# Cross-attention rewritten to compute scores with the context rows on partitions, with the softmax statistics, the step schedule and the buffer pools adapted

A Trainium2 kernel in Tile, reviewed for correctness before it was run.

## The reference

~~~python
import numpy as np
import jax
import jax.numpy as jnp
def _softmax(x, axis=-1):
    return jax.nn.softmax(x, axis=axis)
def _gelu(x):
    return jax.nn.gelu(x, approximate=True)
def _silu(x):
    return jax.nn.silu(x)
def _sigmoid(x):
    return jax.nn.sigmoid(x)
def _layernorm(x, axis=-1, eps=1e-05):
    m = jnp.mean(x, axis=axis, keepdims=True)
    v = jnp.var(x, axis=axis, keepdims=True)
    return (x - m) / jnp.sqrt(v + eps)
def _scatter_add(tgt, idx, src, axis=0):
    return tgt.at[idx].add(src)
def _segment_sum(src, seg, n):
    return jax.ops.segment_sum(src, seg, n)
kernel_name = 'mk_perceiver_d1_seqx_r2_31ae89'
def setup_inputs(seed: int=0):
    np.random.seed(seed)
    _w = jnp.asarray
    def _rec_inputs():
        import jax
        import jax.numpy as jnp
        _rk = jax.random.key(seed)
        x = -0.0003929 + 0.9999 * jax.random.normal(jax.random.fold_in(_rk, 1), (16, 128, 512), jnp.float32)
        _lenS = 128 - jax.random.randint(jax.random.fold_in(_rk, 7), (16,), 0, max(1, 128 // 4) + 1, jnp.int32)
        _lenS2 = 2048 - jax.random.randint(jax.random.fold_in(_rk, 8), (16,), 0, max(1, 2048 // 4) + 1, jnp.int32)
        _ctx_1024P = jax.random.normal(jax.random.fold_in(_rk, 11), (16, 16, 512), jnp.float32)
        _ctx_1024c = jax.random.dirichlet(jax.random.fold_in(_rk, 511), 0.3 * jnp.ones((16,), jnp.float32), (16, 2048))
        _ctx_1024t = jnp.einsum('bsk,bkd->bsd', _ctx_1024c, _ctx_1024P)
        _ctx_1024t = _ctx_1024t * jax.lax.rsqrt(jnp.mean(jnp.square(_ctx_1024t)) + 1e-12) * 0.953939
        ctx_1024 = 4.13588e-05 + 0.999923 * (_ctx_1024t + 0.3 * jax.random.normal(jax.random.fold_in(_rk, 611), (16, 2048, 512), jnp.float32))
        return (x, ctx_1024)
    x, ctx_1024 = _rec_inputs()
    def _L0_xattn_setup():
        import jax, jax.numpy as jnp
        import numpy as np
        key = jax.random.key(seed)
        k1, k2 = jax.random.split(key)
        B, L, V, D = (8, 1024, 512, 512)
        hidden_states = jax.random.normal(k1, (B, L, D), dtype=jnp.float32)
        visual_hidden_state = jax.random.normal(k2, (B, V, D), dtype=jnp.float32)
        return {'hidden_states': hidden_states, 'visual_hidden_state': visual_hidden_state}
    _L0_xattn_all = _L0_xattn_setup()
    _L0_xattn_in = {k: v for k, v in _L0_xattn_all.items() if k in ()}
    del _L0_xattn_all
    def _L0_attn_setup():
        import jax, jax.numpy as jnp
        import numpy as np
        import math
        B, T, C = (2, 1024, 512)
        H, L = (16, 64)
        DH = C // H
        DHE = DH // 2
        THETA = 10000.0
        def _rope_cache(t, dim):
            inv_freq = 1.0 / THETA ** (jnp.arange(0, dim, 2, dtype=jnp.float32) / dim)
            freqs = jnp.arange(t, dtype=jnp.float32)[:, None] * inv_freq[None, :]
            emb = jnp.concatenate((freqs, freqs), axis=-1)
            return (jnp.cos(emb), jnp.sin(emb))
        def _apply_rope(x, cos, sin):
            x1 = x[..., 0::2]
            x2 = x[..., 1::2]
            rot = jnp.stack((-x2, x1), axis=-1).reshape(x.shape)
            return x * cos[None, None] + rot * sin[None, None]
        key = jax.random.key(seed)
        ks = jax.random.split(key, 10)
        s = 0.02
        return {'x': jax.random.normal(ks[0], (B, T, C), jnp.float32), 'Wq_down': jax.random.normal(ks[1], (C, H * L), jnp.float32) * s, 'Wk_down': jax.random.normal(ks[2], (C, H * L), jnp.float32) * s, 'Wv_down': jax.random.normal(ks[3], (C, H * L), jnp.float32) * s, 'Wq_up_c': jax.random.normal(ks[4], (L, DHE), jnp.float32) * s, 'Wq_up_e': jax.random.normal(ks[5], (L, DHE), jnp.float32) * s, 'Wk_up_c': jax.random.normal(ks[6], (L, DHE), jnp.float32) * s, 'Wk_up_e': jax.random.normal(ks[7], (L, DHE), jnp.float32) * s, 'Wv_up': jax.random.normal(ks[8], (L, DH), jnp.float32) * s, 'Wc': jax.random.normal(ks[9], (C, C), jnp.float32) * s}
    _L0_attn_all = _L0_attn_setup()
    _L0_attn_in = {k: v for k, v in _L0_attn_all.items() if k in ('Wq_down', 'Wk_down', 'Wv_down', 'Wq_up_c', 'Wq_up_e', 'Wk_up_c', 'Wk_up_e', 'Wv_up', 'Wc')}
    del _L0_attn_all
    def _L0_ffn_setup():
        import jax, jax.numpy as jnp
        import numpy as np
        B, L, H = (8, 1024, 512)
        E, K, R = (8, 2, 64)
        def _gates(cls_tok, Wr):
            logits = cls_tok @ Wr.T
            top_vals, top_idx = jax.lax.top_k(logits, K)
            neg_inf = jnp.full_like(logits, -jnp.inf)
            rows = jnp.arange(logits.shape[0])[:, None]
            masked = neg_inf.at[rows, top_idx].set(top_vals)
            return jax.nn.softmax(masked, axis=-1)
        key = jax.random.key(seed)
        k1, k2, k3, k4 = jax.random.split(key, 4)
        x = jax.random.normal(k1, (B, L, H), dtype=jnp.float32)
        Wr = jax.random.normal(k2, (E, H), dtype=jnp.float32) * (1.0 / np.sqrt(H))
        A = jax.random.normal(k3, (E, R, H), dtype=jnp.float32) * (1.0 / np.sqrt(H))
        Bw = jax.random.normal(k4, (E, H, R), dtype=jnp.float32) * (1.0 / np.sqrt(R))
        return {'x': x, 'Wr': Wr, 'A': A, 'Bw': Bw}
    _L0_ffn_all = _L0_ffn_setup()
    _L0_ffn_in = {k: v for k, v in _L0_ffn_all.items() if k in ('Wr', 'A', 'Bw')}
    del _L0_ffn_all
    return {'x': x, 'ctx_1024': ctx_1024, 'L0_attn_Wq_down': _L0_attn_in['Wq_down'], 'L0_attn_Wk_down': _L0_attn_in['Wk_down'], 'L0_attn_Wv_down': _L0_attn_in['Wv_down'], 'L0_attn_Wq_up_c': _L0_attn_in['Wq_up_c'], 'L0_attn_Wq_up_e': _L0_attn_in['Wq_up_e'], 'L0_attn_Wk_up_c': _L0_attn_in['Wk_up_c'], 'L0_attn_Wk_up_e': _L0_attn_in['Wk_up_e'], 'L0_attn_Wv_up': _L0_attn_in['Wv_up'], 'L0_attn_Wc': _L0_attn_in['Wc'], 'L0_ffn_Wr': _L0_ffn_in['Wr'], 'L0_ffn_A': _L0_ffn_in['A'], 'L0_ffn_Bw': _L0_ffn_in['Bw']}
def reference(x, ctx_1024, L0_attn_Wq_down, L0_attn_Wk_down, L0_attn_Wv_down, L0_attn_Wq_up_c, L0_attn_Wq_up_e, L0_attn_Wk_up_c, L0_attn_Wk_up_e, L0_attn_Wv_up, L0_attn_Wc, L0_ffn_Wr, L0_ffn_A, L0_ffn_Bw):
    import jax
    import jax.numpy as jnp
    def _L0_xattn_ref(hidden_states, visual_hidden_state):
        import jax, jax.numpy as jnp
        import numpy as np
        scores = jnp.einsum('bld,bvd->blv', hidden_states, visual_hidden_state)
        probs = jax.nn.softmax(scores, axis=-1)
        return jnp.einsum('blv,bvd->bld', probs, visual_hidden_state)
    def _L0_attn_ref(x, Wq_down, Wk_down, Wv_down, Wq_up_c, Wq_up_e, Wk_up_c, Wk_up_e, Wv_up, Wc):
        import jax, jax.numpy as jnp
        import numpy as np
        import math
        B, T, C = (2, 1024, 512)
        H, L = (16, 64)
        DH = C // H
        DHE = DH // 2
        THETA = 10000.0
        def _rope_cache(t, dim):
            inv_freq = 1.0 / THETA ** (jnp.arange(0, dim, 2, dtype=jnp.float32) / dim)
            freqs = jnp.arange(t, dtype=jnp.float32)[:, None] * inv_freq[None, :]
            emb = jnp.concatenate((freqs, freqs), axis=-1)
            return (jnp.cos(emb), jnp.sin(emb))
        def _apply_rope(x, cos, sin):
            x1 = x[..., 0::2]
            x2 = x[..., 1::2]
            rot = jnp.stack((-x2, x1), axis=-1).reshape(x.shape)
            return x * cos[None, None] + rot * sin[None, None]
        b, t, c = x.shape
        q_lat = (x @ Wq_down).reshape(b, t, H, L)
        k_lat = (x @ Wk_down).reshape(b, t, H, L)
        v_lat = (x @ Wv_down).reshape(b, t, H, L)
        q_c = jnp.einsum('bthl,ld->bhtd', q_lat, Wq_up_c)
        q_e = jnp.einsum('bthl,ld->bhtd', q_lat, Wq_up_e)
        k_c = jnp.einsum('bthl,ld->bhtd', k_lat, Wk_up_c)
        k_e = jnp.einsum('bthl,ld->bhtd', k_lat, Wk_up_e)
        v = jnp.einsum('bthl,ld->bhtd', v_lat, Wv_up)
        cos, sin = _rope_cache(t, DHE)
        q = jnp.concatenate([q_c, _apply_rope(q_e, cos, sin)], axis=-1)
        k = jnp.concatenate([k_c, _apply_rope(k_e, cos, sin)], axis=-1)
        scale = 1.0 / math.sqrt(DH)
        scores = jnp.einsum('bhqd,bhkd->bhqk', q, k) * scale
        causal = jnp.tril(jnp.ones((t, t), dtype=bool))
        scores = jnp.where(causal[None, None], scores, -jnp.inf)
        att = jax.nn.softmax(scores, axis=-1)
        y = jnp.einsum('bhqk,bhkd->bhqd', att, v)
        y = y.transpose(0, 2, 1, 3).reshape(b, t, c)
        return y @ Wc
    def _L0_ffn_ref(x, Wr, A, Bw):
        import jax, jax.numpy as jnp
        import numpy as np
        B, L, H = (8, 1024, 512)
        E, K, R = (8, 2, 64)
        def _gates(cls_tok, Wr):
            logits = cls_tok @ Wr.T
            top_vals, top_idx = jax.lax.top_k(logits, K)
            neg_inf = jnp.full_like(logits, -jnp.inf)
            rows = jnp.arange(logits.shape[0])[:, None]
            masked = neg_inf.at[rows, top_idx].set(top_vals)
            return jax.nn.softmax(masked, axis=-1)
        gates = _gates(x[:, 0, :], Wr)
        mid = jnp.einsum('blh,erh->belr', x, A)
        expert_out = jnp.einsum('belr,ehr->belh', mid, Bw)
        weighted = jnp.einsum('be,belh->blh', gates, expert_out)
        return x + weighted
    x = x + _L0_xattn_ref(_layernorm(x, axis=-1), ctx_1024)
    x = x + _L0_attn_ref(_layernorm(x, axis=-1), L0_attn_Wq_down, L0_attn_Wk_down, L0_attn_Wv_down, L0_attn_Wq_up_c, L0_attn_Wq_up_e, L0_attn_Wk_up_c, L0_attn_Wk_up_e, L0_attn_Wv_up, L0_attn_Wc)
    x = x + _L0_ffn_ref(_layernorm(x, axis=-1), L0_ffn_Wr, L0_ffn_A, L0_ffn_Bw)
    return x
_drawn_inputs = setup_inputs
def setup_inputs(seed=0):
    import zlib
    import numpy as np
    out = dict(_drawn_inputs(seed))
    spreads = {}
    factors = {'L0_attn_Wq_down': 8.0,
     'L0_attn_Wk_down': 8.0,
     'L0_attn_Wv_down': 8.0,
     'L0_attn_Wq_up_c': 8.0,
     'L0_attn_Wq_up_e': 8.0,
     'L0_attn_Wk_up_c': 8.0,
     'L0_attn_Wk_up_e': 8.0,
     'L0_attn_Wc': 8.0}
    for name, (base, spread) in spreads.items():
        noise = np.random.default_rng([zlib.crc32(name.encode()), seed]).standard_normal(out[name].shape)
        drawn = base * np.exp(spread * noise) if base else spread * noise
        out[name] = jnp.asarray(drawn.astype(out[name].dtype))
    for name, factor in factors.items():
        out[name] = (out[name] * factor).astype(out[name].dtype)
    return out
~~~

## The kernel before

This version passed the check below.

~~~python
import math
from contextlib import ExitStack
import numpy as np
import concourse.bass as bass
import concourse.tile as tile
from concourse import bacc, mybir
from concourse._compat import with_exitstack
from concourse.bass_utils import run_bass_kernel_spmd
F32 = mybir.dt.float32
I32 = mybir.dt.int32
U32 = mybir.dt.uint32
AF = mybir.ActivationFunctionType
ALU = mybir.AluOpType
AX = mybir.AxisListType
PSUM = bass.MemoryType.PSUM
P = 128
B, S, V, D = 16, 128, 2048, 512
H, L, DH = 16, 64, 32
DE = DH // 2
E, R = 8, 64
KC = D // P
VC = V // 512
HC = H // 4
TOP = 2
EPS = 1e-5
SCALE = 1.0 / math.sqrt(DH)
NEG = -1e30
C_ID, C_MASK, C_COS, C_SIN, C_BLK = 0, 128, 256, 384, 512
C_ONE, C_TWO, C_ONER, C_TWOR, C_RANK, C_P = 514, 515, 516, 517, 518, 519
C_N = 520
PARTNERS = [i ^ 1 for i in range(DH)]
def constants():
    c = np.zeros((P, C_N), np.float32)
    c[:, C_ID : C_ID + P] = np.eye(P)
    c[:, C_MASK : C_MASK + P] = np.where(np.tril(np.ones((S, S), bool)), 0.0, NEG)
    inv = (1.0 / np.float32(10000.0) ** (np.arange(0, DE, 2, dtype=np.float32) / DE)).astype(np.float32)
    freqs = np.arange(S, dtype=np.float32)[:, None] * inv[None, :]
    emb = np.concatenate((freqs, freqs), axis=-1)
    cos, sin = np.ones((DH, S), np.float32), np.zeros((DH, S), np.float32)
    cos[DE:] = np.cos(emb).T
    sin[DE:] = np.sin(emb).T * np.tile(np.array([-1.0, 1.0], np.float32), DE // 2)[:, None]
    c[:, C_COS : C_COS + S] = np.tile(cos, (4, 1))
    c[:, C_SIN : C_SIN + S] = np.tile(sin, (4, 1))
    c[:, C_BLK : C_BLK + 2] = np.arange(P)[:, None] // 32 % 2 == np.arange(2)[None, :]
    at = np.arange(P)
    c[:, C_ONE], c[:, C_TWO] = at < R, at >= R
    c[:, C_ONER], c[:, C_TWOR] = R * (at < R), R * (at >= R)
    c[:, C_RANK], c[:, C_P] = at % R, at
    return c
@with_exitstack
def perceiver_block(ctx: ExitStack, tc: tile.TileContext, io: dict, out: bass.AP):
    nc = tc.nc
    const = ctx.enter_context(tc.tile_pool(name="const", bufs=1))
    p1 = ctx.enter_context(tc.tile_pool(name="p1", bufs=1))
    p2 = ctx.enter_context(tc.tile_pool(name="p2", bufs=2))
    p3 = ctx.enter_context(tc.tile_pool(name="p3", bufs=3))
    p4 = ctx.enter_context(tc.tile_pool(name="p4", bufs=4))
    p5 = ctx.enter_context(tc.tile_pool(name="p5", bufs=5))
    ps_tr = ctx.enter_context(tc.tile_pool(name="ps_tr", bufs=3, space=PSUM))
    ps_sc = ctx.enter_context(tc.tile_pool(name="ps_sc", bufs=2, space=PSUM))
    ps_acc = ctx.enter_context(tc.tile_pool(name="ps_acc", bufs=3, space=PSUM))
    cst = const.tile([P, C_N], F32, name="cst")
    nc.gpsimd.dma_start(cst, io["consts"])
    ident = cst[:, C_ID : C_ID + P]
    ones = const.tile([P, P], F32, name="ones")
    nc.gpsimd.memset(ones, 1.0)
    mhalf = const.tile([P, 1], F32, name="mhalf")
    nc.gpsimd.memset(mhalf, -0.5)
    def matmul(*args, **kwargs):
        tc.keep_in_program_order(nc.tensor.matmul(*args, **kwargs))
    def transpose(*args):
        tc.keep_in_program_order(nc.tensor.transpose(*args))
    written = True
    def load(*args):
        dma = nc.sync.dma_start(*args)
        if written:
            tc.keep_in_program_order(dma)
    def bank(pool, tag, name):
        return pool.tile([P, 512], F32, tag=tag, name=name)
    def column(at):
        return cst[:, at : at + 1]
    def layernorm(src, name, n=P, tag="h"):
        stats = p2.tile([P, 6], F32, tag="stats", name=f"st_{name}")[:n]
        nc.vector.bn_stats(stats, src)
        mv = p2.tile([P, 2], F32, tag="mv", name=f"mv_{name}")[:n]
        nc.vector.bn_aggr(mv, stats)
        rstd = p2.tile([P, 1], F32, tag="rstd", name=f"rs_{name}")[:n]
        nc.gpsimd.tensor_scalar_add(rstd, mv[:, 1:2], EPS)
        nc.gpsimd.tensor_tensor(rstd, rstd, mhalf[:n], ALU.pow)
        h = (p2 if tag == "h" else p1).tile([P, D], F32, tag=tag, name=f"{tag}_{name}")[:n]
        nc.vector.tensor_scalar(h, src, mv[:, 0:1], rstd, ALU.subtract, ALU.mult)
        return h
    def transposed(src, dst, name, at=(0, 1, 2, 3)):
        tr = bank(ps_tr, "tr", f"tr_{name}")
        for c, i in enumerate(at):
            transpose(tr[:, c * P : (c + 1) * P], src[:, i * P : (i + 1) * P], ident)
        nc.scalar.copy(dst, tr.rearrange("p (c t) -> p c t", c=4))
    def turn(src, at, name):
        t = p5.tile([P, 4, P], F32, tag="pT", name=f"pT_{name}")
        transposed(src, t, f"p_{name}", at)
        return t
    w = {}
    def load_weight(n, tag="ctxT"):
        down[n] = []
        for g in range(2):
            t = p4.tile([P, 4, D], F32, tag=tag, name=f"down_{n}_{g}")
            load(
                t, io[f"W{n}_downT"][g * 512 : (g + 1) * 512].rearrange("(a p) c -> p a c", p=P)
            )
            down[n].append(t)
    up = const.tile([P, 3, DH], F32, name="up")
    down = {}
    def fold_products(i, n, g):
        banks = [bank(ps_acc, "acc", f"fold_{n}_{g}_{j}") for j in range(2)]
        for a in range(4):
            for j, ps in enumerate(banks):
                rows = slice(j * L, (j + 1) * L)
                matmul(
                    ps[a * DH : (a + 1) * DH, :], up[rows, i, :], down[n][g][rows, a, :],
                    start=True, stop=True,
                )
        folded = []
        for j, ps in enumerate(banks):
            t = p5.tile([P, D], F32, tag="pT", name=f"folded_{n}_{g}_{j}")
            (nc.vector.tensor_copy if j else nc.scalar.copy)(t, ps)
            folded.append(t)
        return folded
    def fold_turned(n, g, folded):
        if n not in w:
            w[n] = const.tile([P, KC, D], F32, name=f"w_{n}")
        by_head = w[n].rearrange("p c (g a j e) -> p c g a j e", g=2, a=4, j=2)
        for j, t in enumerate(folded):
            tr = bank(ps_tr, "tr", f"tr_fold_{n}_{g}_{j}")
            for c in range(KC):
                transpose(tr[:, c * P : (c + 1) * P], t[:, c * P : (c + 1) * P], ident)
            (nc.vector.tensor_copy if j else nc.scalar.copy)(
                by_head[:, :, g, :, j, :], tr.rearrange("p (c a e) -> p c a e", c=KC, a=4)
            )
    xs, turned_cts, cts = {}, {}, {}
    scores, firsts, values, lasts, routes = {}, {}, {}, {}, {}
    def load_x(b):
        xs[b] = p3.tile([P, D], F32, tag="x", name=f"x_{b}")
        load(xs[b], io["x"][b])
    def load_turned(b, vs=range(VC)):
        for v in vs:
            t = p4.tile([P, KC, 512], F32, tag="ctxT", name=f"ctxT_{b}_{v}")
            load(t, io["ctxT"][b, v])
            turned_cts.setdefault(b, []).append(t)
    def load_ctx(b, vs=range(VC)):
        for v in vs:
            t = p4.tile([P, 4, D], F32, tag="ctx", name=f"ctx_{b}_{v}")
            load(
                t, io["ctx"][b, v * 512 : (v + 1) * 512].rearrange("(p j) d -> p j d", j=4)
            )
            cts.setdefault(b, []).append(t)
    def score(b):
        h = layernorm(xs[b], f"1_{b}")
        yield
        hT = p2.tile([P, KC, S], F32, tag="hT1", name=f"hT1_{b}")
        transposed(h, hT, f"1_{b}")
        yield
        sc = p2.tile([P, V], F32, tag="sc", name=f"sc_{b}")
        mx = p2.tile([P, VC], F32, tag="mx", name=f"mx_{b}")
        for v, ct in enumerate(turned_cts.pop(b)):
            ps = bank(ps_sc, "sc", f"psc_{b}_{v}")
            for c in range(KC):
                matmul(ps, hT[:, c, :], ct[:, c, :], start=(c == 0), stop=(c == KC - 1))
            nc.vector.tensor_scalar(
                sc[:, v * 512 : (v + 1) * 512], ps, 1.0, None, ALU.mult, ALU.max,
                accum_out=mx[:, v : v + 1],
            )
            if v < VC - 1:
                yield
        nm = p2.tile([P, 1], F32, tag="nm", name=f"nm_{b}")
        nc.vector.tensor_reduce(nm, mx, AX.X, ALU.max, negate=True)
        den = p2.tile([P, 1], F32, tag="den", name=f"den_{b}")
        nc.scalar.activation(sc, sc, AF.Exp, bias=nm, accum_out=den)
        rden = p2.tile([P, 1], F32, tag="rden", name=f"rden_{b}")
        nc.vector.reciprocal(rden, den)
        scores[b] = (sc, rden)
        yield
    def attend(b):
        sc, rden = scores.pop(b)
        acc = bank(ps_acc, "acc", f"av_{b}")
        turned = [turn(sc, range(4 * i, 4 * i + 4), f"{b}_{i}") for i in range(2)]
        yield
        for v, ct in enumerate(cts.pop(b)):
            now = turned.pop(0)
            for j in range(4):
                matmul(
                    acc, now[:, j, :], ct[:, j, :],
                    start=(v == 0 and j == 0), stop=(v == VC - 1 and j == 3),
                )
            if v + 2 < VC:
                turned.append(turn(sc, range(4 * (v + 2), 4 * (v + 2) + 4), f"{b}_{v + 2}"))
            if v < VC - 1:
                yield
        x1 = p2.tile([P, D], F32, tag="x1", name=f"x1_{b}")
        nc.vector.scalar_tensor_tensor(x1, acc, rden, xs.pop(b), ALU.mult, ALU.add)
        firsts[b] = (x1, layernorm(x1, f"2_{b}"))
        yield
    def inner(b):
        x1, h = firsts.pop(b)
        hT = p1.tile([P, KC, S], F32, tag="hT2", name=f"hT2_{b}")
        transposed(h, hT, f"2_{b}")
        yield
        heads_first = {}
        for n in ("q", "k"):
            ps = bank(ps_acc, "acc", f"{n}_{b}")
            for m in range(HC):
                for c in range(KC):
                    matmul(
                        ps[:, m * P : (m + 1) * P], w[n][:, c, m * P : (m + 1) * P], hT[:, c, :],
                        start=(c == 0), stop=(c == KC - 1),
                    )
            partner = p1.tile([P, HC, S], F32, tag=f"{n}P", name=f"{n}P_{b}")
            nc.vector.stream_shuffle(partner.rearrange("p c t -> p (c t)"), ps, PARTNERS)
            t = p1.tile([P, HC, S], F32, tag=f"{n}T", name=f"{n}T_{b}")
            nc.vector.tensor_tensor(
                t, ps.rearrange("p (c t) -> p c t", c=HC),
                cst[:, None, C_COS : C_COS + S].to_broadcast([P, HC, S]), ALU.mult,
            )
            nc.gpsimd.tensor_tensor(
                partner, partner, cst[:, None, C_SIN : C_SIN + S].to_broadcast([P, HC, S]), ALU.mult
            )
            nc.vector.tensor_tensor(t, t, partner, ALU.add)
            heads_first[n] = t
            yield
        qT, kT = heads_first["q"], heads_first["k"]
        vv = p2.tile([P, D], F32, tag="vv", name=f"vv_{b}")
        ps = bank(ps_acc, "acc", f"v_{b}")
        for c in range(KC):
            matmul(ps, hT[:, c, :], w["v"][:, c, :], start=(c == 0), stop=(c == KC - 1))
        nc.scalar.copy(vv, ps)
        values[b] = (x1, vv)
        yield
        att = p1.tile([P, H, S], F32, tag="att", name=f"att_{b}")
        nmx = p2.tile([P, H], F32, tag="nmx", name=f"nmx_{b}")
        sm = p2.tile([P, H], F32, tag="sm", name=f"sm_{b}")
        rsm = p2.tile([P, H], F32, tag="rsm", name=f"rsm_{b}")
        kbs = []
        for c in range(HC):
            kb = p4.tile([P, 2, S], F32, tag="kb", name=f"kb_{b}_{c}")
            nc.vector.tensor_tensor(
                kb,
                kT[:, c : c + 1, :].to_broadcast([P, 2, S]),
                cst[:, C_BLK : C_BLK + 2, None].to_broadcast([P, 2, S]),
                ALU.mult,
            )
            kbs.append(kb)
        pss = [
            bank(pool, tag, f"pss_{b}_{tag}_{half}")
            for pool, tag in ((ps_sc, "sc"), (ps_acc, "acc")) for half in range(2)
        ]
        for c, kb in enumerate(kbs):
            for half in range(2):
                of = slice(half * 2 * DH, (half + 1) * 2 * DH)
                matmul(
                    pss[c // 2 * 2 + half][:, c % 2 * 2 * S : (c % 2 + 1) * 2 * S],
                    qT[of, c, :], kb[of].rearrange("p h t -> p (h t)"),
                    start=True, stop=True,
                )
        for group, ps in enumerate(pss):
            hs = slice(4 * group, 4 * group + 4)
            nc.vector.tensor_tensor(
                att[:, hs, :],
                ps.rearrange("p (h t) -> p h t", h=4),
                cst[:, None, C_MASK : C_MASK + S].to_broadcast([P, 4, S]),
                ALU.add,
            )
            nc.vector.tensor_reduce(nmx[:, hs], att[:, hs, :], AX.X, ALU.max)
            nc.vector.tensor_scalar_mul(nmx[:, hs], nmx[:, hs], -SCALE)
            for i in range(hs.start, hs.stop):
                nc.scalar.activation(
                    att[:, i, :], att[:, i, :], AF.Exp,
                    bias=nmx[:, i : i + 1], scale=SCALE, accum_out=sm[:, i : i + 1],
                )
            nc.vector.reciprocal(rsm[:, hs], sm[:, hs])
            nc.vector.tensor_tensor(
                att[:, hs, :], att[:, hs, :], rsm[:, hs, None].to_broadcast([P, 4, S]), ALU.mult
            )
        yield
        flat = att.rearrange("p h t -> p (h t)")
        def heads(c):
            first = c // 2 * 8 + c % 2 * 2
            return first, first + 1, first + 4, first + 5
        now = [turn(flat, heads(c), f"a_{b}_{c}") for c in range(HC)]
        yield
        acc = bank(ps_acc, "acc", f"y_{b}")
        for c in range(HC):
            for j in range(4):
                at = c * P + j * DH
                matmul(
                    acc[j * DH : (j + 1) * DH, c * P : (c + 1) * P],
                    vv[:, at : at + DH], now[c][:, j, :], start=True, stop=True,
                )
        yT = p1.tile([P, HC, S], F32, tag="yT", name=f"yT_{b}")
        nc.scalar.copy(yT, acc.rearrange("p (c t) -> p c t", c=HC))
        yield
        acc = bank(ps_acc, "acc", f"o_{b}")
        for c in range(HC):
            matmul(acc, yT[:, c, :], w["c"][:, c, :], start=(c == 0), stop=(c == HC - 1))
        x2 = p2.tile([P, D], F32, tag="x2", name=f"x2_{b}")
        nc.vector.tensor_tensor(x2, acc, x1, ALU.add)
        lasts[b] = (x2, layernorm(x2, f"3_{b}"))
        yield
    def small(b, n, tag, dtype=F32):
        return p2.tile([P, n], dtype, tag=f"g_{tag}", name=f"g_{tag}_{b}")
    def shares(b, first):
        share, part = small(b, E * KC, "share"), small(b, E, "part")
        share = share.rearrange("p (e c) -> p e c", e=E)
        nc.vector.tensor_tensor(
            share,
            w["r"].rearrange("p c e -> p e c"),
            first[:, None, :].to_broadcast([P, E, KC]),
            ALU.mult,
        )
        nc.vector.tensor_reduce(part, share, AX.X, ALU.add)
        return part
    def route(b, part):
        lg = bank(ps_tr, "tr", f"lg_{b}")
        matmul(lg[:, :E], ones, part, start=True, stop=True)
        z, top, best = small(b, E, "z"), small(b, 8, "top"), small(b, 8, "best", U32)
        nc.vector.tensor_copy(z, lg[:, :E])
        nc.vector.max(top, z)
        nc.vector.max_index(best, top, z)
        at, row, rows = small(b, TOP, "at"), small(b, 1, "row"), small(b, 1, "rows", I32)
        blocks = small(b, TOP, "blocks", I32)
        nc.vector.tensor_copy(at, best[:, :TOP])
        nc.vector.tensor_scalar(blocks, at, float(P), column(C_P), ALU.mult, ALU.add)
        nc.vector.tensor_scalar(row, at[:, 1:2], column(C_TWOR), column(C_RANK), ALU.mult, ALU.add)
        nc.vector.scalar_tensor_tensor(rows, at[:, 0:1], column(C_ONER), row, ALU.mult, ALU.add)
        each = p1.tile([P, TOP, KC * R], F32, tag="each", name=f"each_{b}")
        for i in range(TOP):
            nc.gpsimd.indirect_dma_start(
                each[:, i, :], None, io["A"],
                bass.IndirectOffsetOnAxis(ap=blocks[:, i : i + 1], axis=0),
            )
        wb = p2.tile([P, D], F32, tag="wb", name=f"wb_{b}")
        nc.gpsimd.indirect_dma_start(
            wb, None, io["BT"], bass.IndirectOffsetOnAxis(ap=rows, axis=0)
        )
        wa = p2.tile([P, KC, TOP, R], F32, tag="wa", name=f"wa_{b}")
        nc.gpsimd.tensor_copy(
            wa.rearrange("p c i r -> p i c r"), each.rearrange("p i (c r) -> p i c r", c=KC)
        )
        wa = wa.rearrange("p c i r -> p c (i r)")
        nm, ex, dn, gate = small(b, 1, "nm"), small(b, 1, "ex"), small(b, 1, "dn"), small(b, 1, "gate")
        nc.vector.tensor_scalar_mul(nm, top[:, 0:1], -1.0)
        nc.scalar.activation(ex, top[:, 1:2], AF.Exp, bias=nm)
        nc.vector.tensor_scalar_add(dn, ex, 1.0)
        nc.vector.reciprocal(dn, dn)
        nc.vector.tensor_scalar(gate, ex, column(C_TWO), column(C_ONE), ALU.mult, ALU.add)
        nc.vector.tensor_scalar(gate, gate, dn, None, ALU.mult)
        routes[b] = (wa, wb, gate)
    def early(b):
        x1, vv = values[b]
        def column_of(row, name):
            tr = bank(ps_tr, "tr", f"tr_{name}")
            for c in range(KC):
                matmul(tr[:, c : c + 1], row[:, c * P : (c + 1) * P], ones[:1, :1], start=True, stop=True)
            return tr[:, :KC]
        column = column_of(vv[:1, :], f"v0_{b}")
        v0 = small(b, KC, "v0")
        nc.vector.tensor_copy(v0, column)
        yield
        acc = bank(ps_acc, "acc", f"o0_{b}")
        for c in range(KC):
            matmul(acc[:1, :], v0[:, c : c + 1], w["c"][:, c, :], start=(c == 0), stop=(c == KC - 1))
        row = p1.tile([1, D], F32, tag="row", name=f"row_{b}")
        nc.vector.tensor_tensor(row, acc[:1, :], x1[:1, :], ALU.add)
        h = layernorm(row, f"row_{b}", 1, "hrow")
        yield
        part = shares(b, column_of(h, f"row_{b}"))
        yield
        route(b, part)
        yield
    def experts(b):
        x2, h = lasts.pop(b)
        res = p2.tile([P, D], F32, tag="res", name=f"res_{b}")
        nc.gpsimd.tensor_tensor(res, x2, h, ALU.add)
        hT = p2.tile([P, KC, S], F32, tag="hT3", name=f"hT3_{b}")
        transposed(h, hT, f"3_{b}")
        yield
        if b not in routes:
            route(b, shares(b, hT[:, :, 0]))
            yield
        wa, wb, gate = routes.pop(b)
        ps = bank(ps_acc, "acc", f"mid_{b}")
        for c in range(KC):
            matmul(ps[:, :S], wa[:, c, :], hT[:, c, :], start=(c == 0), stop=(c == KC - 1))
        mid = p2.tile([P, S], F32, tag="mid", name=f"mid_{b}")
        nc.scalar.activation(mid, ps[:, :S], AF.Copy, scale=gate)
        yield
        o = p2.tile([P, D], F32, tag="o", name=f"out_{b}")
        n = D // 2 if b == B - 1 else D
        for at in range(0, D, n):
            cols = slice(at, at + n)
            ps = bank(ps_acc, "acc", f"ffn_{b}_{at}")
            matmul(ps[:, cols], mid, wb[:, cols], start=True, stop=True)
            nc.vector.tensor_tensor(o[:, cols], ps[:, cols], res[:, cols], ALU.add)
            (nc.sync if b == B - 1 else nc.gpsimd).dma_start(out[b][:, cols], o[:, cols])
        yield
    gens = {}
    def step(kind, b, n=1):
        if not 0 <= b < B:
            return
        if (kind, b) not in gens:
            gens[kind, b] = kind(b)
        for _ in range(n):
            next(gens[kind, b])
    load_x(0)
    load_turned(0, [0])
    load_x(1)
    load_turned(0, [1, 2, 3])
    for v in range(VC):
        load_turned(1, [v])
        load_ctx(0, [v])
    load(up, io["up"])
    step(score, 0, 5)
    step(score, 1, 2)
    step(score, 0)
    step(score, 1, 3)
    load_weight("q")
    load_weight("k")
    step(attend, 0, 2)
    step(score, 1)
    load_weight("v", "ctx")
    step(attend, 0, 3)
    load_x(2)
    step(score, 2)
    load_ctx(1, [0, 1])
    load_turned(2)
    load_ctx(1, [2, 3])
    w["c"] = const.tile([P, KC, D], F32, name="w_c")
    load(w["c"], io["Wc"].rearrange("(c p) n -> p c n", p=P))
    w["r"] = const.tile([P, KC, E], F32, name="w_r")
    load(w["r"], io["WrT"].rearrange("(c p) n -> p c n", p=P))
    halves = [(i, n, g) for i, n in enumerate(("q", "k", "v")) for g in range(2)]
    ready = None
    for i, n, g in halves:
        folded = fold_products(i, n, g)
        if ready:
            fold_turned(*ready)
        ready = (n, g, folded)
    step(inner, 0)
    fold_turned(*ready)
    written = False
    for b in range(B - 2):
        if 2 < b + 2 < B:
            load_turned(b + 2)
        step(inner, b, 2)
        step(experts, b - 1)
        step(score, b + 2)
        step(inner, b)
        step(experts, b - 1)
        step(score, b + 2, 3)
        step(attend, b + 1)
        step(inner, b)
        step(attend, b + 1, 2)
        step(score, b + 2)
        step(attend, b + 1)
        step(inner, b)
        step(attend, b + 1)
        if b + 2 < B:
            load_ctx(b + 2)
        if b + 3 < B:
            load_x(b + 3)
        step(inner, b)
        step(experts, b - 1)
        step(inner, b)
        step(inner, b + 1)
        step(experts, b - 1)
        step(score, b + 3)
    y, z = B - 2, B - 1
    step(inner, y, 2)
    step(experts, y - 1)
    step(inner, y)
    step(experts, y - 1)
    step(attend, z, 5)
    step(inner, y)
    step(experts, y - 1)
    step(inner, z)
    step(experts, y - 1)
    step(inner, z, 3)
    step(inner, y)
    step(early, z)
    step(inner, y)
    step(inner, z)
    step(inner, y)
    step(early, z)
    step(experts, y)
    step(inner, z)
    step(early, z)
    step(experts, y)
    step(inner, z)
    step(early, z)
    step(inner, z)
    step(experts, y, 2)
    step(experts, z, 3)
def up_weights(p):
    up = [np.concatenate((p[f"W{n}_up_c"], p[f"W{n}_up_e"]), axis=1) for n in ("q", "k")]
    up = np.stack(up + [p["Wv_up"]], axis=1)
    return np.concatenate((up, up))
def kernel(**inputs):
    def laid(a):
        return np.ascontiguousarray(a)
    p = {k.removeprefix("L0_attn_").removeprefix("L0_ffn_"): np.asarray(v) for k, v in inputs.items()}
    arrays = {
        "x": laid(p["x"]),
        "ctx": laid(p["ctx_1024"]),
        "ctxT": laid(
            p["ctx_1024"].reshape(B, VC, P, 4, KC, P).transpose(0, 1, 5, 4, 3, 2)
        ).reshape(B, VC, P, KC, 512),
        "Wq_downT": laid(p["Wq_down"].T),
        "Wk_downT": laid(p["Wk_down"].T),
        "Wv_downT": laid(p["Wv_down"].T),
        "up": laid(up_weights(p)),
        "Wc": laid(p["Wc"]),
        "WrT": laid(p["Wr"].T),
        "A": laid(p["A"].reshape(E, R, KC, P).transpose(0, 3, 2, 1)).reshape(E * P, KC * R),
        "BT": laid(p["Bw"].transpose(0, 2, 1).reshape(E * R, D)),
        "consts": constants(),
    }
    nc = bacc.Bacc("TRN2", target_bir_lowering=False, num_devices=1)
    io = {
        n: nc.dram_tensor(f"in_{n}_dram", a.shape, F32, kind="ExternalInput").ap()
        for n, a in arrays.items()
    }
    out = nc.dram_tensor("out_0_dram", (B, S, D), F32, kind="ExternalOutput").ap()
    with tile.TileContext(nc) as tc:
        perceiver_block(tc, io, out)
    r = run_bass_kernel_spmd(nc, [{f"in_{n}_dram": a for n, a in arrays.items()}], core_ids=[0])
    return r.results[0]["out_0_dram"]
~~~

## The change

The cross-attention now computes its scores already transposed, with context rows on partitions and queries on the free axis, so the exponentials feed the value matmul directly and the sixteen probability transposes per batch disappear. The per-query maximum is folded elementwise, finished through one PE transpose and a reduction, then spread to all partitions by a matmul of `ones` with a diagonal. The denominator comes from an elementwise sum followed by a one-column matmul against `ones`. Generator steps are re-interleaved to hide the longer softmax chain, and the `pT` pool shrinks from five buffers to four to make room.

~~~diff
--- before.py
+++ after.py
@@ -54,9 +54,8 @@
     p1 = ctx.enter_context(tc.tile_pool(name="p1", bufs=1))
     p2 = ctx.enter_context(tc.tile_pool(name="p2", bufs=2))
     p3 = ctx.enter_context(tc.tile_pool(name="p3", bufs=3))
     p4 = ctx.enter_context(tc.tile_pool(name="p4", bufs=4))
-    p5 = ctx.enter_context(tc.tile_pool(name="p5", bufs=5))
     ps_tr = ctx.enter_context(tc.tile_pool(name="ps_tr", bufs=3, space=PSUM))
     ps_sc = ctx.enter_context(tc.tile_pool(name="ps_sc", bufs=2, space=PSUM))
     ps_acc = ctx.enter_context(tc.tile_pool(name="ps_acc", bufs=3, space=PSUM))
     cst = const.tile([P, C_N], F32, name="cst")
@@ -95,9 +94,9 @@
         for c, i in enumerate(at):
             transpose(tr[:, c * P : (c + 1) * P], src[:, i * P : (i + 1) * P], ident)
         nc.scalar.copy(dst, tr.rearrange("p (c t) -> p c t", c=4))
     def turn(src, at, name):
-        t = p5.tile([P, 4, P], F32, tag="pT", name=f"pT_{name}")
+        t = p4.tile([P, 4, P], F32, tag="pT", name=f"pT_{name}")
         transposed(src, t, f"p_{name}", at)
         return t
     w = {}
     def load_weight(n, tag="ctxT"):
@@ -120,9 +119,9 @@
                     start=True, stop=True,
                 )
         folded = []
         for j, ps in enumerate(banks):
-            t = p5.tile([P, D], F32, tag="pT", name=f"folded_{n}_{g}_{j}")
+            t = p4.tile([P, D], F32, tag="pT", name=f"folded_{n}_{g}_{j}")
             (nc.vector.tensor_copy if j else nc.scalar.copy)(t, ps)
             folded.append(t)
         return folded
     def fold_turned(n, g, folded):
@@ -158,42 +157,65 @@
         yield
         hT = p2.tile([P, KC, S], F32, tag="hT1", name=f"hT1_{b}")
         transposed(h, hT, f"1_{b}")
         yield
-        sc = p2.tile([P, V], F32, tag="sc", name=f"sc_{b}")
-        mx = p2.tile([P, VC], F32, tag="mx", name=f"mx_{b}")
+        sc = p2.tile([P, VC, 4, S], F32, tag="sc", name=f"sc_{b}")
+        mx = p1.tile([P, 4, S], F32, tag="mx", name=f"mx_{b}")
         for v, ct in enumerate(turned_cts.pop(b)):
-            ps = bank(ps_sc, "sc", f"psc_{b}_{v}")
-            for c in range(KC):
-                matmul(ps, hT[:, c, :], ct[:, c, :], start=(c == 0), stop=(c == KC - 1))
-            nc.vector.tensor_scalar(
-                sc[:, v * 512 : (v + 1) * 512], ps, 1.0, None, ALU.mult, ALU.max,
-                accum_out=mx[:, v : v + 1],
-            )
+            ps = bank(ps_sc, "sc", f"psc_{b}_{v}").rearrange("p (j t) -> p j t", j=4)
+            for j in range(4):
+                for c in range(KC):
+                    matmul(
+                        ps[:, j, :], ct[:, c, j * P : (j + 1) * P], hT[:, c, :],
+                        start=(c == 0), stop=(c == KC - 1),
+                    )
+            nc.scalar.copy(sc[:, v], ps)
+            if v:
+                nc.vector.tensor_tensor(mx, ps, mx if v > 1 else sc[:, 0], ALU.max)
             if v < VC - 1:
                 yield
+        def halved(t, op):
+            nc.vector.tensor_tensor(t[:, :2], t[:, :2], t[:, 2:], op)
+            nc.vector.tensor_tensor(t[:, 0], t[:, 0], t[:, 1], op)
+            return t[:, 0]
+        most = halved(mx, ALU.max)
+        yield
+        tr = bank(ps_tr, "tr", f"tr_m_{b}")
+        transpose(tr[:, :S], most, ident)
         nm = p2.tile([P, 1], F32, tag="nm", name=f"nm_{b}")
-        nc.vector.tensor_reduce(nm, mx, AX.X, ALU.max, negate=True)
-        den = p2.tile([P, 1], F32, tag="den", name=f"den_{b}")
-        nc.scalar.activation(sc, sc, AF.Exp, bias=nm, accum_out=den)
-        rden = p2.tile([P, 1], F32, tag="rden", name=f"rden_{b}")
-        nc.vector.reciprocal(rden, den)
-        scores[b] = (sc, rden)
+        nc.vector.tensor_reduce(nm, tr[:, :S], AX.X, ALU.max, negate=True)
+        diag = p1.tile([P, S], F32, tag="diag", name=f"diag_{b}")
+        nc.vector.tensor_scalar(diag, ident, nm, None, ALU.mult)
+        yield
+        spread = bank(ps_tr, "tr", f"spread_{b}")
+        matmul(spread[:, :S], ones, diag, start=True, stop=True)
+        for v in range(VC):
+            nc.vector.tensor_tensor(
+                sc[:, v], sc[:, v], spread[:, None, :S].to_broadcast([P, 4, S]), ALU.add
+            )
+            nc.scalar.activation(sc[:, v], sc[:, v], AF.Exp)
+        sums = p1.tile([P, 4, S], F32, tag="sums", name=f"sums_{b}")
+        for v in range(1, VC):
+            nc.vector.tensor_tensor(sums, sc[:, v], sums if v > 1 else sc[:, 0], ALU.add)
+        part = p2.tile([P, S], F32, tag="part", name=f"part_{b}")
+        nc.vector.tensor_tensor(sums[:, :2], sums[:, :2], sums[:, 2:], ALU.add)
+        nc.vector.tensor_tensor(part, sums[:, 0], sums[:, 1], ALU.add)
+        scores[b] = (sc, part)
         yield
     def attend(b):
-        sc, rden = scores.pop(b)
+        sc, part = scores.pop(b)
         acc = bank(ps_acc, "acc", f"av_{b}")
-        turned = [turn(sc, range(4 * i, 4 * i + 4), f"{b}_{i}") for i in range(2)]
-        yield
         for v, ct in enumerate(cts.pop(b)):
-            now = turned.pop(0)
             for j in range(4):
                 matmul(
-                    acc, now[:, j, :], ct[:, j, :],
+                    acc, sc[:, v, j, :], ct[:, j, :],
                     start=(v == 0 and j == 0), stop=(v == VC - 1 and j == 3),
                 )
-            if v + 2 < VC:
-                turned.append(turn(sc, range(4 * (v + 2), 4 * (v + 2) + 4), f"{b}_{v + 2}"))
+            if v == 0:
+                den = bank(ps_tr, "tr", f"den_{b}")
+                matmul(den[:, :1], part, ones[:, :1], start=True, stop=True)
+                rden = p2.tile([P, 1], F32, tag="rden", name=f"rden_{b}")
+                nc.vector.reciprocal(rden, den[:, :1])
             if v < VC - 1:
                 yield
         x1 = p2.tile([P, D], F32, tag="x1", name=f"x1_{b}")
         nc.vector.scalar_tensor_tensor(x1, acc, rden, xs.pop(b), ALU.mult, ALU.add)
@@ -419,15 +441,23 @@
     load(up, io["up"])
     step(score, 0, 5)
     step(score, 1, 2)
     step(score, 0)
-    step(score, 1, 3)
+    step(score, 1)
+    step(score, 0)
+    step(score, 1)
+    step(score, 0)
+    step(score, 1)
     load_weight("q")
     load_weight("k")
-    step(attend, 0, 2)
+    step(attend, 0)
+    step(score, 1)
+    step(attend, 0)
     step(score, 1)
     load_weight("v", "ctx")
-    step(attend, 0, 3)
+    step(attend, 0)
+    step(score, 1)
+    step(attend, 0)
     load_x(2)
     step(score, 2)
     load_ctx(1, [0, 1])
     load_turned(2)
@@ -454,32 +484,34 @@
         step(score, b + 2)
         step(inner, b)
         step(experts, b - 1)
         step(score, b + 2, 3)
-        step(attend, b + 1)
         step(inner, b)
         step(attend, b + 1, 2)
         step(score, b + 2)
         step(attend, b + 1)
         step(inner, b)
+        step(score, b + 2)
         step(attend, b + 1)
         if b + 2 < B:
             load_ctx(b + 2)
         if b + 3 < B:
             load_x(b + 3)
         step(inner, b)
         step(experts, b - 1)
         step(inner, b)
+        step(score, b + 2)
         step(inner, b + 1)
         step(experts, b - 1)
         step(score, b + 3)
     y, z = B - 2, B - 1
     step(inner, y, 2)
     step(experts, y - 1)
     step(inner, y)
     step(experts, y - 1)
-    step(attend, z, 5)
+    step(attend, z, 2)
     step(inner, y)
+    step(attend, z, 2)
     step(experts, y - 1)
     step(inner, z)
     step(experts, y - 1)
     step(inner, z, 3)
~~~

## The check

The check is the build for the chip, then a run in the instruction-level simulator with its race detector on. The run must end, and the outputs must be finite and agree with the reference within bounds. The ways it can end:

A. it passes
B. a data race: two accesses to the same memory (SBUF, PSUM or DRAM) that nothing orders, a PSUM bank conflict among them
C. a semaphore race: a wait that different increments can meet, or an increment or clear that is not ordered with a wait and can change what the wait sees
D. deadlock or hang: instructions wait on each other for ever, whether the build finds the cycle, the simulator stops, or the run times out
E. NaN or inf turns up in an output or on the way
F. wrong values: finite, but they differ from the reference by more than the check allows
G. a read of memory that was never written or still holds another tile's data, or an access out of bounds
H. the build refuses the kernel: no space, an operand or instruction that the hardware rules do not allow, or a check of the builder such as low-precision accumulation
I. the chip stops the program with an error

## The review, before the run

**Layout.** `ctxT` holds `[d, kc, j*128+p]` for context row `v*512+4p+j`. With `ct[:, c, j*P:(j+1)*P]` stationary and `hT[:, c, :]` moving, `ps[p, j, t]` is the score of that row for query t. The `ctx` tile uses "(p j) d -> p j d", so `matmul(acc, sc[:, v, j, :], ct[:, j, :])` pairs the same rows. Safe.

**Softmax.**
- `mx` is first written whole at v=1 from `ps` and `sc[:, 0]`, then folded over v=2 and v=3 and halved to `mx[:, 0]`.
- After the transpose, `nm[t]` is the negated maximum. `ones.T @ diag` puts `nm[t]` in every row, so any rounding of it is common to one query and cancels.
- `sums` covers all four v and all four j. `part.T @ ones[:, :1]` gives the denominator per query on partitions, as `scalar_tensor_tensor(x1, acc, rden, ...)` needs.
- No unwritten byte is read: only `tr[:, :S]`, `spread[:, :S]` and `den[:, :1]` are used.

**PSUM accumulation.** The four j groups in one bank run one after another, and each is finished before the next `start`. The q/k projection already does this. `den` sits in a different bank from the open `acc` group, so its `start` clears nothing of `acc`.

**Bank collision.** `nc.scalar.copy(sc[:, v], ps)` and the vector max both read one bank. The Trainium skill's PSUM page says ScalarE and VectorE reads of one bank and quadrant collide. Both accesses go through the same tile, and Tile serializes same-bank pairs within a tensor, reads included.

**Step counts.** `score` yields 8 times: two, then three for v=0..2, then maximum, diagonal and end. The prologue gives batch 0 5+1+1+1 and batch 1 2+1+1+1+1+1+1. Later batches get 1 plus 1+3+1+1+1. `attend` yields 4 times and gets 1+1+1+1, 2+1+1, or 2+2 in the tail. No generator overruns, and `scores[b]` is set before each first `attend` step.

**Single-buffer tiles.**
- `mx_1` is first written at step 4 of score 1, after score 0's step 7 has issued the transpose that frees `mx_0`.
- `diag_0` is consumed at score 0's step 8, before `diag_1`.
- `sums` lives within one step.
- In the loop, score b+1 is finished before score b+2 starts its banks.

**Slots and deadlock.**
- `pT`: the folds hold at most 2+2, and `inner` takes four, freed by the `y_` matmuls before the next batch's turns. Four slots suffice.
- `acc` in the tail: `av_z` stays open across `inner` step 5, which takes two more `acc` banks. That makes three of three, and the earlier k and v banks are evacuated without later PE work.
- `sc` needs two slots, since attend b is over before score b+2 writes.
- `tr` tiles are evacuated by work that depends only on earlier PE instructions.
- Pinned loads: `down_k_1` waits for score 1's v=3, which needs only `ctx_0` and `ctxT_1`, both queued ahead of it. `down_v` waits on the first attend steps. There is no cycle.

**SBUF space.** This is the place that deserves the least trust. Bytes per partition, padded to 32:

| Pool | Bytes |
|---|---|
| const | 35904 |
| p1 | 31232 |
| p2 | 2 × 30592 = 61184 |
| p3 | 6144 |
| p4 | 77824 |
| total | 212288 |

The usable size is about 208 KiB, 224 − 16 KiB (the Trainium skill's SBUF page), so a few hundred bytes remain. Keeping five `pT` buffers would need 214336 and overflow. A few built-in constants still fit.

**Operands.** Each vector instruction has at most one PSUM tensor input, GpSimd touches none, and the outputs of the changed instructions are fp32. `AF.Exp` without a bias uses the default zero.

**Numerics.** All fp32, with exponents at most about zero and a denominator of at least about one.

Chances: A 79, B 6, C 1, D 4, E 1, F 2, G 1, H 5, I 1.
Forecast: A

## The result

The version passed the check.

## An earlier try

An earlier version of this change deadlocked:

~~~text
DeadlockException: Deadlock detected!
Tile sums_0_284 (needed by I-285, InstTensorTensor from kernel.py::199) is waiting for a slot of tag 'mx' of pool 'p1' (bufs=1); all of that tag's slots are held by mx_1_230.
Tile down_k_1_316 (needed by I-317, InstDMACopy from kernel.py::75) is waiting for a slot of tag 'ctxT' of pool 'p4' (bufs=4); all of that tag's slots are held by ctxT_1_3_113, down_k_0_314, down_q_0_310, down_q_1_312.
If the tiles on a line above must be live at the same time, raise bufs= for their tag or give some of them another tag.
  line 564, in kernel: with tile.TileContext(nc) as tc:
~~~

From that version to this one:

~~~diff
--- before.py
+++ after.py
@@ -55,7 +55,6 @@
     p2 = ctx.enter_context(tc.tile_pool(name="p2", bufs=2))
     p3 = ctx.enter_context(tc.tile_pool(name="p3", bufs=3))
     p4 = ctx.enter_context(tc.tile_pool(name="p4", bufs=4))
-    p5 = ctx.enter_context(tc.tile_pool(name="p5", bufs=5))
     ps_tr = ctx.enter_context(tc.tile_pool(name="ps_tr", bufs=3, space=PSUM))
     ps_sc = ctx.enter_context(tc.tile_pool(name="ps_sc", bufs=2, space=PSUM))
     ps_acc = ctx.enter_context(tc.tile_pool(name="ps_acc", bufs=3, space=PSUM))
@@ -96,7 +95,7 @@
             transpose(tr[:, c * P : (c + 1) * P], src[:, i * P : (i + 1) * P], ident)
         nc.scalar.copy(dst, tr.rearrange("p (c t) -> p c t", c=4))
     def turn(src, at, name):
-        t = p5.tile([P, 4, P], F32, tag="pT", name=f"pT_{name}")
+        t = p4.tile([P, 4, P], F32, tag="pT", name=f"pT_{name}")
         transposed(src, t, f"p_{name}", at)
         return t
     w = {}
@@ -121,7 +120,7 @@
                 )
         folded = []
         for j, ps in enumerate(banks):
-            t = p5.tile([P, D], F32, tag="pT", name=f"folded_{n}_{g}_{j}")
+            t = p4.tile([P, D], F32, tag="pT", name=f"folded_{n}_{g}_{j}")
             (nc.vector.tensor_copy if j else nc.scalar.copy)(t, ps)
             folded.append(t)
         return folded
@@ -194,7 +193,7 @@
                 sc[:, v], sc[:, v], spread[:, None, :S].to_broadcast([P, 4, S]), ALU.add
             )
             nc.scalar.activation(sc[:, v], sc[:, v], AF.Exp)
-        sums = p1.tile([P, 4, S], F32, tag="mx", name=f"sums_{b}")
+        sums = p1.tile([P, 4, S], F32, tag="sums", name=f"sums_{b}")
         for v in range(1, VC):
             nc.vector.tensor_tensor(sums, sc[:, v], sums if v > 1 else sc[:, 0], ALU.add)
         part = p2.tile([P, S], F32, tag="part", name=f"part_{b}")
~~~

## Which parts matter

Each of these was run through the same check:

- the change without its part at lines 58 to 58 (from `p5 = ctx.enter_context(tc.tile_pool(name="p5", bufs=5))`) of the kernel before: passed the check
- the change without its part at lines 162 to 195 (from `sc = p2.tile([P, V], F32, tag="sc", name=f"sc_{b}")`) of the kernel before: was refused by the build ("StopIteration:  /   line 541, in kernel: perceiver_block(tc, io, out) /   line 423, in perceiver_block: step(score, 0)")

## Why

**Where the earlier try broke.** The earlier version gave `sums` the tag of `mx` in `p1`, one slot. The steps of `score` are: 1 layernorm, 2 `hT`, 3 to 5 for v=0..2, 6 v=3 and the halved maximum, 7 transpose and `diag`, 8 spread, exponentials, `sums` and `part`.

In the prologue's code order, `mx_1` is first written in step 4 of score 1. `sums_0` is first written in step 8 of score 0, the very next step. So `mx_1` takes the slot first and `sums_0` waits for it, as the message says.

`mx_1` is released only by score 1's step 7, `transpose(tr[:, :S], most, ident)`. The PE is pinned to program order by `tc.keep_in_program_order`. Ahead of that transpose stand score 1's v=3 matmuls, and ahead of those stands attend 0's `matmul(den[:, :1], part, ones[:, :1], start=True, stop=True)`. That matmul needs `part_0`, which needs `sums_0`. The cycle closes.

The second line of the message follows from it. In code order `ctxT_1_3` is loaded before `down_k_1`. Its readers, score 1's v=3 matmuls, are stuck behind `den_0`, so `down_k_1` waits for that slot.

**What this version changes.** `sums = p1.tile([P, 4, S], F32, tag="sums", name=f"sums_{b}")` has its own slot. `sums_0` can then be written while `mx_1` lives, `part_0` follows, `den_0` runs, and the PE reaches the transpose. The only other changes between the two versions are `pT` going from five buffers to four and the removal of `p5`. Neither appears in the cycle.

**Space.** The new tag costs 2048 bytes per partition and the dropped `pT` buffer returns 2048, so both versions come to 212288 by count. Four `pT` slots are enough for this schedule: the build finished. Five together with the new tag was not run.

The run without the part at line 58 restored only the empty pool `p5`. It shows the pool declaration is harmless and says nothing of five buffers.

**Step counts.** The generator body and the schedule must change together. The old `score` yields six times. The new prologue's seventh call for batch 0 fails, which agrees with the refusal "StopIteration" at `step(score, 0)`. The new body yields eight times, and every batch gets eight calls or fewer.

**Layout.** `ct[:, c, j * P : (j + 1) * P]` gives rows `4p+j`, and the `ctx` load "(p j) d -> p j d" puts the same rows at `ct[:, j, :]`. A different order on one side would give rows other rows' weights; this was not run.

**Statistics.** `mx` starts from `sc[:, 0]` and `ps` at v=1, so it is never read unwritten. The matmul of `ones` with `diag` gives every partition the same negated maximum per query. The denominator uses the same exponentials as the numerator.

**PSUM.** `nc.scalar.copy(sc[:, v], ps)` and the vector maximum read one bank. Tile orders them because both go through one tile. In the tail, `av_z` and two score banks fill `ps_acc` exactly. No run isolates these two places.

**Not settled.** One passing run does not show how much slack the `acc`, `tr` or `pT` slots have, and no run isolates the tag from the pool change.

## On a chip

The Trainium skill's PSUM page says that two engines reading one bank and quadrant at once raise an error and mostly return wrong data, so a chip run rests on the ordering built for `nc.scalar.copy(sc[:, v], ps)` and the vector maximum. No run shown tells how accurate `AF.Exp` is on a chip inside this softmax, nor whether the new schedule is faster.

## The review in hindsight

The forecast was right. The step nearest to the earlier try's fault was the section on single-buffer tiles: it placed `mx_1` against score 0's step 7, and its line "`sums` lives within one step" is why one buffer is enough for its own tag.

One argument names the right loads but leaves a gap: "`down_k_1` waits for score 1's v=3, which needs only `ctx_0` and `ctxT_1`, both queued ahead of it." Pinned PE order puts score 1's v=3 matmuls behind attend 0's `den` matmul. They therefore also need `part_0`, and through it `sums_0`. That is the path on which the earlier try deadlocked. The conclusion holds here because `sums` does not wait for the slot of `mx_1`, and the review did not link the two. Following `part` from `attend` back into `score` would have shown it.

The review gave the least trust to SBUF space. The earlier try broke elsewhere: at two score generators interleaved over a single-buffer tag.

## What to carry to other kernels

When two generators are interleaved, treat a tag with one buffer as a lock: list its tiles in the code order of their first writes, then follow each holder's last reader through any pinned engine order. Two tiles that never overlap within one batch can still overlap across batches, and sharing a tag between them can then close a cycle. When a generator gains or loses a yield, recount every call of it in the schedule, since a call too many ends in StopIteration and a call too few can leave work unissued.
